# A change to a kernel

A Trainium2 kernel in raw Bass. Each change is traced through the code before it is run; then its result is given, and at the end why.

## The inputs

The reference program's inputs, by name, type and shape:

~~~text
L0_attn_x: float32 [8, 1024, 256]
L0_attn_conv1_w: float32 [1024, 1, 5]
L0_attn_conv1_b: float32 [1024]
L0_attn_conv2_w: float32 [256, 4, 5]
L0_attn_conv2_b: float32 [256]
L0_attn_ln0_g: float32 [256]
L0_attn_ln0_b: float32 [256]
L0_attn_Wq: float32 [4, 256, 256]
L0_attn_bq: float32 [4, 256]
L0_attn_Wk: float32 [4, 256, 256]
L0_attn_bk: float32 [4, 256]
L0_attn_Wv: float32 [4, 256, 256]
L0_attn_bv: float32 [4, 256]
L0_attn_lnA_g: float32 [4, 256]
L0_attn_lnA_b: float32 [4, 256]
L0_attn_W1: float32 [256, 1024]
L0_attn_b1: float32 [1024]
L0_attn_W2: float32 [1024, 256]
L0_attn_b2: float32 [256]
L0_attn_ln2_g: float32 [256]
L0_attn_ln2_b: float32 [256]
L0_ffn_fc1_A: float32 [64, 256, 64]
L0_ffn_fc1_B: float32 [64, 64, 1024]
L0_ffn_fc2_A: float32 [64, 1024, 64]
L0_ffn_fc2_B: float32 [64, 64, 256]
L0_ffn_fc1_logits: float32 [64]
L0_ffn_fc2_logits: float32 [64]
~~~

## The kernel

This version passes the check below. Parts that the changes do not touch are left out, as marked.

~~~python
import concourse.bass as bass
from concourse import mybir
from contextlib import ExitStack
F32 = mybir.dt.float32
F32R = mybir.dt.float32r
U32 = mybir.dt.uint32
I32 = mybir.dt.int32
ALU = mybir.AluOpType
ACT = mybir.ActivationFunctionType
P = 128
ENGINES = ("tensor", "vector", "scalar", "gpsimd", "sync")
class Stage:
    def __init__(self, nc, ctx, label):
        self.nc, self.ctx, self.label = nc, ctx, label
        self.queue = {e: [] for e in ENGINES}
# ... lines 16 to 18 left out
    def do(self, engine, make, done=None, after=(), dma=None, apart=False):
        if done is not None:
            if engine not in self.sem:
                self.sem[engine] = self.ctx.enter_context(self.nc.semaphore(f"{self.label}_{engine}"))
                self.count[engine] = 0
            self.count[engine] += 1
            assert done not in self.event, done
            self.event[done] = (engine, self.count[engine])
        if dma is not None:
            if dma not in self.dma_sem:
                tag = "_".join(str(x) for x in dma) if isinstance(dma, tuple) else dma
                self.dma_sem[dma] = self.ctx.enter_context(self.nc.semaphore(f"{self.label}_dma_{tag}"))
                self.dma_count[dma] = 0
                self.dma_engine[dma] = engine
            self.dma_count[dma] += 1
        apart = apart or engine in ("gpsimd", "sync")
        if apart and engine not in self.relay:
            self.relay[engine] = self.ctx.enter_context(self.nc.semaphore(f"{self.label}_relay_{engine}"))
        self.queue[engine].append((make, done, after, dma, apart))
# ... lines 38 to 41 left out
        engine, k = self.event[name]
        n = self.count[engine]
        return self.sem[engine], n, n * (1 - back) + k
    def credit(self, engine, eng):
        if engine in self.sem:
            eng.sem_inc(self.sem[engine], self.count[engine])
        for name, count in self.dma_count.items():
            if self.dma_engine[name] == engine:
                eng.sem_inc(self.dma_sem[name], 16 * count)
    def emit(self, engine, eng, iteration, where_is=None, ops=None):
        seen = {}
        for make, done, after, dma, apart in (self.queue[engine] if ops is None else ops):
            waited = False
            for item in after:
                if isinstance(item, At):
                    stage, name, where, back = item.stage, item.name, item.iteration, 0
                    if isinstance(where, str):
                        where = where_is[where]
                elif isinstance(item, LastUse):
                    stage, name, where, back = item.stage, item.banks.last[item.bank], where_is[item.iteration], 0
                elif isinstance(item, BankFree):
                    stage, name, where, back = self, item.banks.last[item.bank], iteration, 1
                elif isinstance(item, Prev):
                    stage, name, where, back = self, item.name, iteration, 1
                else:
                    stage, name, where, back = self, item, iteration, 0
                sem, per, const = stage.value(name, where, back)
                spot = (stage.label, id(sem), id(where))
                if seen.get(spot, -1) >= const:
                    continue
                seen[spot] = const
                eng.wait_ge(sem, where * per + const)
                waited = True
                if engine == "sync" and not isinstance(iteration, int):
                    eng.sem_inc(self.relay[engine], 1)
                    waited = False
            if waited and apart and not isinstance(iteration, int):
                eng.sem_inc(self.relay[engine], 1)
            inst = make(eng)
            if done is not None:
                inst.then_inc(self.sem[engine], 1)
            if dma is not None:
                inst.then_inc(self.dma_sem[dma], 16)
class Prev:
    def __init__(self, name):
        self.name = name
class At:
    def __init__(self, stage, name, iteration):
        self.stage, self.name, self.iteration = stage, name, iteration
class Banks:
    def __init__(self, tensors):
        self.tensors, self.turn, self.last = tensors, 0, {}
    def take(self, reader):
        b = self.turn % len(self.tensors)
        self.turn += 1
        free = self.last.get(b, None)
        self.last[b] = reader
        return self.tensors[b], (free if free is not None else BankFree(self, b))
class BankFree:
    def __init__(self, banks, bank):
        self.banks, self.bank = banks, bank
class LastUse:
    def __init__(self, stage, banks, bank, iteration):
        self.stage, self.banks, self.bank, self.iteration = stage, banks, bank, iteration
def mm(out, lhsT, rhs, start=True, stop=True):
    return lambda e: e.matmul(out, lhsT, rhs, start=start, stop=stop)
def mm3(parts):
    def make(e):
        for out, (wh, wl), (xh, xl), start, stop in parts:
            e.matmul(out, wh, xh, start=start, stop=False)
            e.matmul(out, wh, xl, start=False, stop=False)
# ... lines 113 to 119 stand in the diff
    MT = G // P
    CP = H // 32
    TILES = MT * S
    LANES = 2
    HB = 4
    xg = x.rearrange("b (g s) c -> b g s c", s=S)
    ctx = ExitStack()
    with ctx:
        sb = lambda n, s, d=F32: ctx.enter_context(nc.sbuf_tensor(n, s, d))
        pb = lambda n, s: ctx.enter_context(nc.psum_tensor(n, s, F32))
        band1 = sb("band1", [P, CP * HB * P])
        band1_hi = sb("band1_hi", [P, CP * HB, P], F32R)
        band1_lo = sb("band1_lo", [P, CP * HB, P], F32R)
        band2 = sb("band2", [P, CP * HB, 3, 32])
        bias1 = sb("bias1", [P, CP * HB])
        bias2 = sb("bias2", [P, CP])
        gain = sb("gain0", [P, H])
        shift = sb("shift0", [P, H])
        identity = sb("identityA", [P, P])
# ... lines 139 to 143 left out
        hidden = sb("hidden", [P, 2, HB, G + 2])
        convT = sb("convT", [P, 2, G])
        y = [sb(f"yA{l}", [P, TILES, H]) for l in range(LANES)]
        h = [sb(f"hA{l}", [P, TILES, H]) for l in range(LANES)]
        stats = sb("statsA", [P, LANES, TILES, 6])
        moments = sb("momentsA", [P, LANES, TILES, 2])
        var_eps = sb("var_epsA", [P, LANES, TILES])
        rstd = sb("rstdA", [P, LANES, TILES])
        xt_ps = [pb(f"xt_ps{i}", [P, 2, G]) for i in range(2)]
        hid_ps = [pb(f"hid_ps{i}", [P, 2, G]) for i in range(3)]
        conv_ps = pb("conv_ps", [P, 512])
        back_ps = [pb(f"back_ps{i}", [P, MT, P]) for i in range(2)]
        setup = Stage(nc, ctx, "convset")
        work = Stage(nc, ctx, "conv")
        tail = Stage(nc, ctx, "convtail")
        PARTS = 4
# ... lines 160 to 169 stand in the diff
        b1f = lambda t: t[:, :, :].rearrange("p b n -> p (b n)")
        for k in range(PARTS):
            cols = slice(k * width, (k + 1) * width)
            setup.do("vector", lambda e, c=cols: e.tensor_copy(b1f(band1_hi)[:, c], band1[:, c]), done=("hi", k),
                     after=[("band1", k)])
            setup.do("vector", lambda e, c=cols: e.tensor_tensor(
# ... lines 176 to 183 left out
        def load(l, reg):
# ... lines 185 to 187 left out
            def copy(p0, p1, mt, w0, w1, s0, g0):
                def make(e):
                    src = xg[bass.ds(b(e), 1), g0:g0 + p1 - p0, s0:s0 + w1 - w0, :]
# ... lines 191 to 209 left out
        def earlier(kind, n, ring):
            return [(kind, n - ring)] if n >= ring else [Prev((kind, n - ring + n_steps))]
        def to_channels(n):
# ... lines 213 to 228 left out
            flat = lambda t: t[:, :, :].rearrange("p a g -> p (a g)")
# ... lines 230 to 235 left out
        def conv1(n):
            l, cp = steps[n]
            r = n % 2
            for cg in range(2):
# ... lines 240 to 248 left out
                for j in range(2):
                    blk = 2 * cg + j
                    work.do("scalar", lambda e, j=j, blk=blk, bank=bank: e.activation(
# ... lines 252 to 254 left out
                        after=[("hid", k), At(setup, "bias1", 0)] + earlier("conv", n, 2))
        def conv2(n):
            l, cp = steps[n]
            r = n % 2
            for d in range(3):
                for blk in range(HB):
# ... lines 261 to 267 stand in the diff
        def to_tokens(n):
            l, cp = steps[n]
            r = n % 2
            bank = back_ps[r]
            for mt in range(MT):
                work.do("tensor", lambda e, mt=mt: e.transpose(bank[:, mt, :], convT[:, r, mt * P:(mt + 1) * P],
# ... lines 274 to 286 left out
        def finish(l):
            stage = (work, tail)[l]
            last = ("y", (l + 1) * CP - 1)
            return layernorm_pieces(
                stage, l, [y[l][:, t, :] for t in range(TILES)], [h[l][:, t, :] for t in range(TILES)],
                stats[:, l], moments[:, l], var_eps[:, l], rstd[:, l], minus_half, 1e-12, gain[:, :], shift[:, :],
                ready=[At(work, last, "same iteration") if l else last], free=[Prev(("h0", l))], done=("ln", l),
                first=[At(setup, "small", 0), At(setup, "half", 0)], step=TILES // 2)
        for l in range(LANES):
            def store(e, l=l):
                b = reg[e] * LANES + l
# ... lines 298 to 303 stand in the diff
        marks = []
        for n in range(n_steps + 3):
            if n < n_steps:
# ... lines 307 to 320 left out
        for piece in pieces:
            before = {e: len(tail.queue[e]) for e in ENGINES if e != "sync"}
            piece()
            parts.append({e: tail.queue[e][before[e]:] for e in before})
        (store_0,), (store_1,) = work.queue["sync"], tail.queue["sync"]
        loads = []
        for l in range(LANES):
# ... lines 328 to 333 stand in the diff
                def put(eng, stage, i, ops):
                    reg[eng] = i
                    stage.emit(name, eng, i, {"iteration before": i - 1, "same iteration": i}, ops)
                def steps(eng, i, first=False):
                    at = 0
                    for mark, part in zip(marks, parts):
                        put(eng, work, i, work.queue[name][at:mark[name]])
# ... lines 341 to 346 stand in the diff
                        put(eng, work, 0, loads[l])
                    put(eng, work, 1, loads[0])
                    put(eng, work, 0, [store_0])
                    put(eng, work, 1, loads[1])
                    with eng.Fori(1, trips - 1) as i:
                        put(eng, tail, i - 1, [store_1])
                        put(eng, work, i + 1, loads[0])
                        put(eng, work, i, [store_0])
                        put(eng, work, i + 1, loads[1])
                    put(eng, tail, trips - 2, [store_1])
                    put(eng, work, trips - 1, [store_0])
                    put(eng, tail, trips - 1, [store_1])
                    for stage, l in ((work, 0), (tail, 1)):
# ... lines 360 to 368 stand in the diff
                    steps(eng, 0, first=True)
                    with eng.Fori(1, trips) as i:
                        steps(eng, i)
                    for part in parts:
                        put(eng, tail, trips - 1, part[name])
# ... lines 374 to 376 left out
def attention_phase(nc, h_in, h_out, T, H, wqkv, rows, bq, bk, rope, tables):
    B = h_in.shape[0]
    L = wqkv.shape[0] - 1
    TILES = T // P
    DUOS = TILES // 2
    CB = H // P
    NH = 16
    HD = H // NH
    HB = P // HD
    LANES = 2
    TQ = 512
    QH = T // TQ
    BV, GAIN, SHIFT = range(3)
    ROWS = 3
    HT = TILES // QH
    ctx = ExitStack()
    with ctx:
        sb = lambda n, s, d=F32: ctx.enter_context(nc.sbuf_tensor(n, s, d))
        pb = lambda n, s: ctx.enter_context(nc.psum_tensor(n, s, F32))
# ... lines 396 to 402 left out
        cos_k = sb("cos_k", [P, TILES, H])
        sin_k = sb("sin_k", [P, TILES, H])
        cos_q = sb("cos_q", [P, CB, T])
        sin_q = sb("sin_q", [P, CB, T])
        identity = sb("identityB", [P, P])
# ... lines 408 to 410 left out
        ones = sb("onesB", [P, P])
# ... lines 412 to 427 left out
        G = sb("G", [P, CB, H + 1])
# ... lines 429 to 438 left out
        stats = sb("statsB", [P, TILES, 6])
        moments = sb("momentsB", [P, TILES, 2])
        var_eps = sb("var_epsB", [P, TILES])
        rstd = sb("rstdB", [P, TILES])
        banks = Banks([pb(f"bank{i}", [P, 512]) for i in range(5)])
        g_ps = [pb(f"g_ps{i}", [P, 512]) for i in range(CB)]
        m_ps = pb("m_ps", [P, 512])
        setup = Stage(nc, ctx, "attset")
        pair = Stage(nc, ctx, "attpair")
        lay = Stage(nc, ctx, "att")
        k_bank = {}
        reg = {}
        two = lambda a: a.unsqueeze(1).broadcast_to([P, 2, a.shape[-1]])
        w3 = wqkv.rearrange("l p (c n) -> l p c n", c=CB)
        for dst, src in ((identity, tables["eye"]), (bqs, bq), (bks, bk)):
            setup.do("scalar", lambda e, d=dst, s=src: e.dma_start(d[:, :], s), dma="first")
        setup.do("scalar", lambda e: e.dma_start(w_raw[:, :, :], w3[0, :, :, 0:2 * H]), dma="w0")
        for name, dst, src in (("cos_k", cos_k, rope["cos_k"]), ("sin_k", sin_k, rope["sin_k"]),
                               ("cos_q", cos_q, rope["cos_q"]), ("sin_q", sin_q, rope["sin_q"])):
            setup.do("scalar", lambda e, d=dst, s=src: e.dma_start(d[:, :, :].rearrange("p a b -> p (a b)"), s), dma=name)
        for dst, src in ((rot, tables["rot"]), (kv_mask, tables["kv_mask"]), (head_mask, tables["head_mask"])):
# ... lines 460 to 474 left out
        def row(which, at=0, n=H):
# ... lines 476 to 484 left out
        def split_h(s, half, stage=None, blocks=range(CB)):
# ... lines 486 to 509 left out
        def project(s, half, which, col, bias, dst, used, sums=None, small=()):
# ... lines 511 to 528 left out
        def keys(s, half, small=()):
# ... lines 530 to 562 left out
        def gram(s, u, small=()):
# ... lines 564 to 638 left out
        def outputs(s, u, small=(), adder="gpsimd"):
# ... lines 640 to 656 left out
        def moments_of(s, half):
            sl = slice(HT * half, HT * (half + 1))
            for t in range(HT * half, HT * (half + 1)):
                lay.do("vector", lambda e, t=t: e.bn_stats(stats[:, t, :], y[:, t, :]), done=("stats", s, t),
                       after=[("y", s, t // 2)])
            for t in range(HT * half, HT * (half + 1)):
                lay.do("vector", lambda e, t=t: e.bn_aggr(moments[:, t, :], stats[:, t, :]), done=("mom", s, t),
                       after=[("stats", s, t)], apart=True)
            lay.do("vector", lambda e: e.tensor_scalar(var_eps[:, sl], moments[:, sl, 1], 1e-12, None, ALU.add),
                   done=("var", s, half), after=[("mom", s, HT * (half + 1) - 1)])
            lay.do("gpsimd", lambda e: e.tensor_tensor(rstd[:, sl], var_eps[:, sl], minus_half[:, 0:HT], ALU.pow),
                   done=("rstd", s, half), after=[("var", s, half), At(setup, "half", 0)])
# ... lines 669 to 677 left out
        def finish_on_vector(s, half):
            tiles = range(HT * half, HT * (half + 1))
            for t in tiles:
                lay.do("vector", lambda e, t=t: e.scalar_tensor_tensor(
                    y[:, t, :], y[:, t, :], moments[:, t, 0:1], row(GAIN)(e), ALU.subtract, ALU.mult),
                    done=("centred", s, t), after=[("mom", s, t)])
            for t in tiles:
                lay.do("vector", lambda e, t=t: e.scalar_tensor_tensor(
                    h[s][:, t, 0:H], y[:, t, :], rstd[:, t:t + 1], row(SHIFT)(e), ALU.mult, ALU.add),
                    done=("ln", s, half) if t == tiles[-1] else ("ln_part", s, t),
                    after=[("rstd", s, half), ("centred", s, t), ("G", s, DUOS - 1)])
# ... lines 689 to 734 left out
        small = denominators(0)
# ... lines 736 to 766 left out
        small = denominators(1)
        outputs(0, 3, small, adder="vector")
        between(small, len(small))
        turned_kv(1)
        split_h(0, 0, blocks=range(1, CB))
        moments_of(0, 1)
# ... lines 773 to 786 stand in the diff
            def store(e, s=s):
                return e.dma_start(batch(e, h_out, s), h[s][:, :, 0:H])
            pair.do("sync", store, dma=("sent", s), after=[At(lay, ("ln", s, 1), "last layer")])
        with nc.Block() as block:
            def body(name):
                def emit_pair(eng, i, ops, layer=None):
                    where = {"pair": i, "last layer": i * L + (L - 1), "layer before": i * L - 1}
                    reg[eng] = (i, layer)
                    pair.emit(name, eng, i, where, ops)
                def layers(eng, i):
                    if lay.queue[name]:
# ... lines 798 to 800 left out
                def transfers(eng):
# ... lines 802 to 813 left out
                    for s in range(LANES):
                        sem, per, const = pair.value(("sent", s), 0)
                        eng.wait_ge(sem, (B // LANES - 1) * per + const)
                def program(eng):
# ... lines 818 to 823 left out
                    else:
                        with eng.Fori(0, B // LANES) as i:
                            emit_pair(eng, i, pair.queue[name])
                            layers(eng, i)
# ... lines 828 to 834 stand in the diff
    LANES = 2
    TOK = T // LANES
    TILES = TOK // P
    GEL = 5
    B2, GAIN, SHIFT = range(3)
    ctx = ExitStack()
    with ctx:
        sb = lambda n, s, d=F32: ctx.enter_context(nc.sbuf_tensor(n, s, d))
        split = lambda n, s: (sb(n + "_hi", s, F32R), sb(n + "_lo", s, F32R))
# ... lines 844 to 878 stand in the diff
            setup.do("sync", lambda e, src=src, w=w_in: e.dma_start(w, src), dma=("w", n))
# ... lines 880 to 885 stand in the diff
        h_rows = h_in.rearrange("b p (m f) -> b m p f", m=LANES)
        x_rows = x.rearrange("b (m p s) c -> b m p (s c)", m=LANES, p=P)
        o_rows = out.rearrange("b (m p s) c -> b m p (s c)", m=LANES, p=P)
        pick = lambda e, a, s: a[bass.ds(reg[e], 1), s].rearrange("a p f -> (a p) f")
        now = lambda name: At(ahead, name, "this batch")
        before = lambda name: At(work, name, "batch before")
# ... lines 892 to 898 left out
        def transposes(k, s):
            src = (hs, x1)[k][s]
# ... lines 901 to 1014 left out
        with nc.Block() as block:
            def body(name):
                def batch(eng, i, last=False):
                    reg[eng] = i
                    work.emit(name, eng, i, {"this batch": i}, work.queue[name][:mark[name]])
                    if not last:
                        reg[eng] = i + 1
                        ahead.emit(name, eng, i + 1, {"batch before": i})
# ... lines 1023 to 1032 stand in the diff
                        batch(eng, i)
                    batch(eng, B - 1, last=True)
                    if name == "sync":
                        for s in range(LANES):
                            sem, per, const = work.value(("out_sent", s), 0)
                            eng.wait_ge(sem, (B - 1) * per + const)
# ... lines 1039 to 1072 stand in the diff
        AT = (sb("AT_hi", [P, 2, 1024], F32R), sb("AT_lo", [P, 2, 1024], F32R))
# ... lines 1074 to 1118 stand in the diff
            A_d, B_d = comp[bases[f][0]], comp[bases[f][1]]
            d_in, d_out = A_d.shape[1], B_d.shape[2]
            MB = d_in // P
            NW = min(512, d_out)
            WA = min(512, d_in)
            A_BANKS = d_in // WA
# ... lines 1125 to 1127 left out
            def chosen_number(e, f, q, half):
                if (e, q, half) not in number:
                    number[e, q, half] = e.value_load(picks[0:1, bass.ds(reg[e] * 4 + (f * K + 2 * q + half), 1)],
                                                      min_val=0, max_val=N - 1)
                return number[e, q, half]
            def load_pair(f, q, stage, a_rows, B_d, MB, d_out):
                for half in range(2):
# ... lines 1135 to 1146 stand in the diff
                             after=[ready, free], apart=True)
                    stage.do("vector", lambda e: e.scalar_tensor_tensor(lo, src, weight(e), hi.bitcast(F32),
                                                                        ALU.mult, ALU.subtract), done=done_lo, after=[done_hi])
                else:
                    stage.do("scalar", lambda e: e.activation(hi, src, ACT.Copy), done=done_hi, after=[ready, free])
                    stage.do("vector", lambda e: e.tensor_tensor(lo, src, hi.bitcast(F32), ALU.subtract), done=done_lo,
                             after=[done_hi])
            def prepare(f, q, stage, MB, WA, A_BANKS, d_out, small_a, work):
                weight = lambda e: w_col[:, f, bass.ds(reg[e] * 2 + q, 1)]
                multiplied = Prev(("mm", 1)) if q else At(work, ("mm", 0), "before")
                for m in range(MB):
                    at = m * P
# ... lines 1159 to 1172 stand in the diff
                    for n in range(d_out // NW):
                        at = m * d_out + n * NW
                        parts.append((acc[at // 512][:, at % 512:at % 512 + NW],
# ... lines 1176 to 1189 left out
        for f, (hi, lo) in enumerate((up, down)):
            for i in range(4):
                cols = slice(i * 512, (i + 1) * 512)
                fl = lambda t: t[:, :, :].rearrange("p a b -> p (a b)")[:, cols]
                last = At(stages[f][0][1], ("mm", 1), K // 4 - 1)
# ... lines 1195 to 1200 left out
        def wait_for(eng, stage, name, iteration=0):
            sem, per, const = stage.value(name, iteration)
            eng.wait_ge(sem, iteration * per + const)
        with nc.Block() as block:
            def body(name):
                def group(eng, f, i, last=False):
                    (ahead, work), mark, _ = stages[f]
                    emit = lambda ops: (number.clear(), work.emit(name, eng, i, {"this": i}, ops))
                    reg[eng] = i
                    emit(work.queue[name][:mark[name]])
                    if not last:
                        reg[eng] = i + 1
                        number.clear()
                        ahead.emit(name, eng, i + 1, {"before": i})
# ... lines 1215 to 1222 stand in the diff
                        work.credit(name, eng)
# ... lines 1224 to 1249 stand in the diff
                        post[f].emit(name, eng, 0)
                return program
            for name in ENGINES:
                getattr_block(block, name)(body(name))
def layernorm_pieces(stage, key, ins, outs, stats, moments, var_eps, rstd, minus_half, eps, gain, shift,
# ... lines 1255 to 1290 left out
    steps = (measure, centre, apply) if gain is not None else (measure, apply)
    return [lambda f=f, a=a: f(a, min(a + step, n)) for f in steps for a in range(0, n, step)]
def fixed(operand, e):
    return operand(e) if callable(operand) else operand
def getattr_block(block, name):
# ... lines 1296 to 1306 stand in the diff
    x = f("x")
    H = x.shape[2]
    c1, c2 = f("conv1_w"), f("conv2_w")
    d = {"x": x}
    w1 = c1.reshape(H // 16, 2, 8, 4, 5)
    b1 = np.zeros((8, 2, 8, H // 16, 2, 4, 8, 4), c1.dtype)
# ... lines 1313 to 1318 left out
    w2 = c2.reshape(H // 8, 8, 4, 5)
# ... lines 1320 to 1328 left out
    bias1 = f("conv1_b").reshape(H // 8, 32).T
    d["bias1"] = np.ascontiguousarray(np.tile(bias1, (4, 1)))
    bias2 = f("conv2_b").reshape(H // 32, 4, 1, 8)
# ... lines 1332 to 1334 left out
    L, T = w.shape[0], x.shape[1]
# ... lines 1336 to 1340 left out
    inv = (np.float32(1) / np.float32(10000) ** (np.arange(0, H, 2, dtype=np.float32) / np.float32(H))).astype(np.float32)
# ... lines 1342 to 1345 left out
    rows = lambda a: np.ascontiguousarray(order(a).reshape(T // 128, 128, H).transpose(1, 0, 2).reshape(128, -1))
    cols = lambda a: np.ascontiguousarray(order(a).reshape(T, H).T.reshape(2, 128, T).transpose(1, 0, 2).reshape(128, -1))
# ... lines 1348 to 1362 left out
    logits = np.stack([g("fc1_logits"), g("fc2_logits")])
    d["logits"], d["logit_col"] = logits.reshape(1, -1), np.ascontiguousarray(logits.T)
    n = np.arange(64, dtype=np.float32)
    d["index"] = np.concatenate([n[:, None], np.tile(n[None, :32], (64, 1))], axis=1)
# ... lines 1367 to 1379 left out
    shape = inputs["L0_attn_x"].shape
    t["out"] = nc.dram_tensor("out_0", shape, _mybir.dt.float32, kind="ExternalOutput").ap()
    rows = (shape[0], 128, shape[1] * shape[2] // 128)
    t["h0"] = nc.dram_tensor("h0", rows, _mybir.dt.float32, kind="Internal").ap()
    t["h4"] = nc.dram_tensor("h4", rows, _mybir.dt.float32, kind="Internal").ap()
# ... lines 1385 to 1387 left out
~~~

## The check

Each version is built for the chip and then run in the instruction-level simulator with its race detector on. The run must end, and the outputs must be finite and agree with the reference within bounds. A version can fail by a data race, a semaphore race, a deadlock, NaN or inf, wrong values, a read of memory that it has not written, or a refusal by the build. The simulator fills memory that was never written with NaN and refuses most reads of bytes that still belong to an earlier tile.

## Change 1, to the kernel above

~~~diff
--- before.py
+++ after.py
@@ -113,7 +113,7 @@
             last = e.matmul(out, wl, xh, start=False, stop=stop)
         return last
     return make
-def conv_phase(nc, x, bands1, bands2, conv1_b, conv2_b, ln0, eye, h0):
+def conv_phase(nc, x, bands1, bands2, conv1_b, conv2_b, ln0, eye, h0, comp, tri, w_col, picks):
     B, N, H = x.shape
     S, W, TAPS_AHEAD = 4, 8, 2
     G = N // S
@@ -160,10 +160,14 @@
         width = CP * HB * P // PARTS
         setup.do("scalar", lambda e: e.dma_start(identity[:, :], eye), dma="identity")
         setup.do("scalar", lambda e: e.dma_start(bias1[:, :], conv1_b), dma="bias1")
-        for k in range(PARTS):
-            cols = slice(k * width, (k + 1) * width)
-            setup.do("scalar", lambda e, c=cols: e.dma_start(band1[:, c], bands1[:, c]), dma=("band1", k))
-        setup.do("scalar", lambda e: e.dma_start(band2[:, :, :, :].rearrange("p b d n -> p (b d n)"), bands2), dma="small")
+        half2 = CP * HB * 3 * 32 // 2
+        flat2 = band2[:, :, :, :].rearrange("p b d n -> p (b d n)")
+        for dst, src, n, k in ((band1, bands1, width, 0), (flat2, bands2, half2, 0), (band1, bands1, width, 1),
+                               (flat2, bands2, half2, 1), (band1, bands1, width, 2), (band1, bands1, width, 3)):
+            cols = slice(k * n, (k + 1) * n)
+            setup.do("scalar", lambda e, d=dst, s=src, c=cols: e.dma_start(d[:, c], s[:, c]),
+                     dma=("band1" if src is bands1 else "band2", k),
+                     after=[At(work, ("x", 0), 0)] if (dst is flat2 or k) else [])
         setup.do("scalar", lambda e: e.dma_start(bias2[:, :], conv2_b), dma="small")
         setup.do("scalar", lambda e: e.dma_start(gain[:, :], ln0[0:1, :].partition_broadcast(P)), dma="small")
         setup.do("scalar", lambda e: e.dma_start(shift[:, :], ln0[1:2, :].partition_broadcast(P)), dma="small")
@@ -261,7 +265,7 @@
                     work.do("tensor", mm(conv_ps[32 * blk:32 * blk + 32, 0:G], band2[:, 4 * cp + blk, d, :],
                                          hidden[:, r, blk, d:d + G], d == 0, d == 2),
                             done=("conv", n) if d == 2 and blk == HB - 1 else None,
-                            after=[("hidden", 2 * n + 1), At(setup, "small", 0), At(setup, "pad2", 0), At(setup, "pad3", 0)] + earlier("convT", n, 1))
+                            after=[("hidden", 2 * n + 1), At(setup, ("band2", 2 * cp // CP), 0), At(setup, "pad2", 0), At(setup, "pad3", 0)] + earlier("convT", n, 1))
             work.do("vector", lambda e: e.tensor_scalar(convT[:, r, :], conv_ps[:, 0:G], bias2[:, cp:cp + 1], None,
                                                         ALU.add),
                     done=("convT", n), after=[("conv", n), At(setup, "small", 0)] + earlier("back", n, 2))
@@ -298,6 +302,8 @@
                 return e.dma_start(h0[bass.ds(b, 1), :, :].rearrange("a p f -> (a p) f"),
                                    h[l][:, :, :].rearrange("p t c -> p (t c)"))
             (work, tail)[l].do("sync", store, dma=("h0", l), after=[("ln", l)])
+        ranks = rank_stage(nc, ctx, comp, tri, w_col, picks, back_ps[0][:, :, :].rearrange("p a b -> p (a b)"),
+                           back_ps[1][:, :, :].rearrange("p a b -> p (a b)"))
         reg = {}
         pieces = finish(0)
         pieces.insert(4, lambda: None)
@@ -328,6 +334,10 @@
             work.queue["sync"] = []
             load(l, reg)
             loads.append(work.queue["sync"])
+        splits = setup.queue["vector"]
+        band_splits = []
+        for k in range(1, PARTS):
+            band_splits += [splits[2 * k:2 * k + 2], []]
         trips = B // LANES
         with nc.Block() as block:
             def body(name):
@@ -341,6 +351,8 @@
                         at = mark[name]
                         if not first:
                             put(eng, tail, i - 1, part[name])
+                        elif name == "vector":
+                            put(eng, setup, 0, band_splits.pop(0) if band_splits else [])
                     put(eng, work, i, work.queue[name][at:])
                 def transfers(eng):
                     for l in range(LANES):
@@ -360,9 +372,13 @@
                         sem, per, const = stage.value(("h0", l), 0)
                         eng.wait_ge(sem, (trips - 1) * per + const)
                 def program(eng):
-                    for stage in (setup, work, tail):
+                    for stage in (setup, work, tail, ranks):
                         stage.credit(name, eng)
-                    setup.emit(name, eng, 0)
+                    early = {"vector": 2, "scalar": 3}.get(name, len(setup.queue[name]))
+                    put(eng, setup, 0, setup.queue[name][:early])
+                    put(eng, ranks, 0, ranks.queue[name])
+                    if name == "scalar":
+                        put(eng, setup, 0, setup.queue[name][early:])
                     if name == "sync":
                         transfers(eng)
                         return
@@ -773,14 +789,14 @@
         finish_on_vector(0, 1)
         outputs(1, 0)
         outputs(1, 1)
-        moments_of(1, 0)
         outputs(1, 2, adder="vector")
         outputs(1, 3, adder="vector")
         split_h(0, 1)
+        moments_of(1, 0)
+        moments_of(1, 1)
         normalise(1, 0)
+        finish_on_vector(1, 1)
         affine(1, 0)
-        moments_of(1, 1)
-        finish_on_vector(1, 1)
         for half in range(QH):
             split_h(0, half, pair)
         for s in range(LANES):
@@ -828,7 +844,7 @@
                 return program
             for name in ENGINES:
                 getattr_block(block, name)(body(name))
-def ffn_phase(nc, x, h_in, out, w1, b1, w2, rows2, comp, eye, tri):
+def ffn_phase(nc, x, h_in, out, w1, b1, w2, rows2, comp, eye, w_col, picks):
     B, T, H = x.shape
     F = w1.shape[1] // (H // P)
     CB, FB = H // P, F // P
@@ -844,35 +860,18 @@
         up = [split("up0", [P, CB, F]), split("up1", [P, CB, F])]
         down = [split("down0", [P, FB, H]), split("down1", [P, FB, H])]
         identity = sb("identityC", [P, P])
-        compose_phase(nc, up[1], down[1], comp, identity, eye, tri)
-        pb = lambda n, s: ctx.enter_context(nc.psum_tensor(n, s, F32))
         b1s = sb("b1s", [P, FB])
         vec = sb("vecC", [P, 3 * H])
         minus_half = sb("minus_halfC", [P, TILES])
-        hs = [sb(f"hC{s}", [P, TILES, H]) for s in range(LANES)]
         x_both = sb("xC", [P, LANES, TILES, H])
-        xs = [x_both[:, s, :, :] for s in range(LANES)]
-        y = [sb(f"yC{s}", [P, TILES, H]) for s in range(LANES)]
-        x1 = [sb(f"x1{s}", [P, TILES, H]) for s in range(LANES)]
-        aT = [split(f"aT{s}", [P, CB, TOK]) for s in range(LANES)]
-        act = [split(f"act{s}", [P, FB, TOK]) for s in range(LANES)]
         gel = sb("gel", [P, GEL, TOK])
         zero = sb("zeroC", [P, 512], F32R)
-        stats = sb("statsC", [P, LANES, TILES, 6])
-        moments = sb("momentsC", [P, LANES, TILES, 2])
-        var_eps = sb("var_epsC", [P, LANES, TILES])
-        rstd = sb("rstdC", [P, LANES, TILES])
-        turn = [pb(f"turn{i}", [P, TOK]) for i in range(CB)]
-        banks = Banks([pb(f"bankC{i}", [P, 512]) for i in range(6)])
         setup = Stage(nc, ctx, "ffnset")
-        ahead = Stage(nc, ctx, "ffnahead")
-        work = Stage(nc, ctx, "ffn")
-        reg = {}
+        flat = lambda t: t[:, :, :].rearrange("p a b -> p (a b)")
         setup.do("scalar", lambda e: e.dma_start(b1s[:, :], b1), dma="consts")
         setup.do("scalar", lambda e: e.dma_start(vec[:, :], rows2.partition_broadcast(P)), dma="consts")
         setup.do("gpsimd", lambda e: e.memset(minus_half[:, :], -0.5), done="half")
         setup.do("gpsimd", lambda e: e.memset(zero[:, :].bitcast(F32), 0.0), done="zero")
-        flat = lambda t: t[:, :, :].rearrange("p a b -> p (a b)")
         for n, (src, (hi, lo)) in enumerate(((w1, up[0]), (w2, down[0]))):
             w_in = (gel[:, :, :].rearrange("p a b -> p (a b)"), x_both[:, :, :, :].rearrange("p s a b -> p (s a b)"))[n]
             w_in = w_in[:, 0:src.shape[1]]
@@ -880,6 +879,23 @@
             setup.do("scalar", lambda e, d=flat(hi), w=w_in: e.activation(d, w, ACT.Copy), done=("w_hi", n), after=[("w", n)])
             setup.do("vector", lambda e, d=flat(lo), g=flat(hi), w=w_in: e.tensor_tensor(d, w, g.bitcast(F32), ALU.subtract),
                      done=("w_lo", n), after=[("w_hi", n)])
+        compose_phase(nc, up[1], down[1], comp, identity, eye, w_col, picks, setup)
+        pb = lambda n, s: ctx.enter_context(nc.psum_tensor(n, s, F32))
+        hs = [sb(f"hC{s}", [P, TILES, H]) for s in range(LANES)]
+        xs = [x_both[:, s, :, :] for s in range(LANES)]
+        y = [sb(f"yC{s}", [P, TILES, H]) for s in range(LANES)]
+        x1 = [sb(f"x1{s}", [P, TILES, H]) for s in range(LANES)]
+        aT = [split(f"aT{s}", [P, CB, TOK]) for s in range(LANES)]
+        act = [split(f"act{s}", [P, FB, TOK]) for s in range(LANES)]
+        stats = sb("statsC", [P, LANES, TILES, 6])
+        moments = sb("momentsC", [P, LANES, TILES, 2])
+        var_eps = sb("var_epsC", [P, LANES, TILES])
+        rstd = sb("rstdC", [P, LANES, TILES])
+        turn = [pb(f"turn{i}", [P, TOK]) for i in range(CB)]
+        banks = Banks([pb(f"bankC{i}", [P, 512]) for i in range(6)])
+        ahead = Stage(nc, ctx, "ffnahead")
+        work = Stage(nc, ctx, "ffn")
+        reg = {}
         weights = [At(setup, ("w_lo", 1), 0)]
         consts = [At(setup, "consts", 0), At(setup, "half", 0)]
         vrow = lambda k: vec[:, k * H:(k + 1) * H]
@@ -1023,10 +1039,8 @@
                         reg[eng] = i
                     work.emit(name, eng, i, {"this batch": i}, work.queue[name][mark[name]:])
                 def program(eng):
-                    setup.credit(name, eng)
                     ahead.credit(name, eng)
                     work.credit(name, eng)
-                    setup.emit(name, eng, 0)
                     reg[eng] = 0
                     ahead.emit(name, eng, 0, {"batch before": -1})
                     with eng.Fori(0, B - 1) as i:
@@ -1039,34 +1053,74 @@
                 return program
             for name in ENGINES:
                 getattr_block(block, name)(body(name))
-def compose_phase(nc, up, down, comp, identity, eye, tri):
-    logits, bases, R = comp["logits"], (("A1", "B1"), ("A2", "B2")), 64
-    N = 64
-    K = 32
+def rank_stage(nc, ctx, comp, tri, w_col, picks, rows_ps, picks_ps):
+    logits = comp["logits"]
+    N = logits.shape[1] // 2
+    K = picks.shape[1] // 2
+    R = P // 2
+    sb = lambda n, s, d=F32: ctx.enter_context(nc.sbuf_tensor(n, s, d))
+    row = sb("logit_row", [N, 2, N])
+    col = sb("logit_col", [N, 2])
+    before = sb("before", [N, N])
+    index = sb("index", [N, 1 + K])
+    more = sb("more", [N, 2, N])
+    same = sb("same", [N, 2, N])
+    rank = sb("rank", [N, 2])
+    top = sb("top", [N, 2])
+    expo = sb("expo", [N, 2])
+    chosen = sb("chosen", [N, 2])
+    onesN = sb("onesN", [N, P])
+    weight = sb("weight", [N, 2, P])
+    place = sb("place", [N, 2, K])
+    inv_sum = sb("inv_sum", [P, 2])
+    total = sb("total", [P, 2])
+    w_row = sb("w_row", [P, 2, K])
+    pre = Stage(nc, ctx, "rank")
+    pre.do("scalar", lambda e: e.dma_start(row[:, :, :].rearrange("n a b -> n (a b)"), logits.partition_broadcast(N)), dma="in")
+    pre.do("scalar", lambda e: e.dma_start(col[:, :], comp["logit_col"]), dma="in")
+    pre.do("scalar", lambda e: e.dma_start(before[:, :], tri), dma="in")
+    pre.do("scalar", lambda e: e.dma_start(index[:, :], comp["index"]), dma="in")
+    pre.do("gpsimd", lambda e: e.memset(onesN[:, :], 1.0), done="ones")
+    V = lambda make, done=None, after=(): pre.do("vector", make, done=done, after=after)
+    for f in range(2):
+        V(lambda e, f=f: e.tensor_scalar(more[:, f, :], row[:, f, :], col[:, f:f + 1], None, ALU.is_gt), ("more", f), ["in"])
+        V(lambda e, f=f: e.scalar_tensor_tensor(same[:, f, :], row[:, f, :], col[:, f:f + 1], before[:, :],
+                                                ALU.is_equal, ALU.mult), ("same", f), [])
+    X = mybir.AxisListType.X
+    V(lambda e: e.tensor_tensor(more[:, :, :], more[:, :, :], same[:, :, :], ALU.add), "both", [("same", 1)])
+    V(lambda e: e.tensor_reduce(rank[:, :], more[:, :, :], X, ALU.add), "rank", ["both"])
+    V(lambda e: e.tensor_reduce(top[:, :], row[:, :, :], X, ALU.max), "top", [])
+    V(lambda e: e.tensor_scalar(chosen[:, :], rank[:, :], float(K), None, ALU.is_lt), "chosen", ["rank"])
+    V(lambda e: e.tensor_tensor(expo[:, :], col[:, :], top[:, :], ALU.subtract), "less_top", ["top"])
+    pre.do("scalar", lambda e: e.activation(expo[:, :], expo[:, :], ACT.Exp), done="exp", after=["less_top"])
+    V(lambda e: e.tensor_tensor(expo[:, :], expo[:, :], chosen[:, :], ALU.mult), "kept", ["exp", "chosen"])
+    for f in range(2):
+        V(lambda e, f=f: e.tensor_scalar(weight[:, f, :], onesN[:, :], expo[:, f:f + 1], None, ALU.mult), ("weight", f), ["kept", "ones"])
+        V(lambda e, f=f: e.tensor_scalar(place[:, f, :], index[:, 1:1 + K], rank[:, f:f + 1], None, ALU.is_equal), ("place", f), ["in"])
+    for f in range(2):
+        pre.do("tensor", mm(rows_ps[:, f * K:(f + 1) * K], weight[:, f, :], place[:, f, :]), done=("w_row", f),
+               after=[("place", 1)])
+        pre.do("tensor", mm(picks_ps[0:1, f * K:(f + 1) * K], index[:, 0:1], place[:, f, :]), done=("pick", f),
+               after=[])
+    V(lambda e: e.tensor_copy(w_row[:, :, :].rearrange("p a b -> p (a b)"), rows_ps[:, 0:2 * K]), "w_row", [("pick", 1)])
+    V(lambda e: e.tensor_copy(picks[:, :], picks_ps[0:1, 0:2 * K]), "picks", [])
+    V(lambda e: e.tensor_reduce(total[:, :], w_row[:, :, :], X, ALU.add), "total", ["w_row"])
+    V(lambda e: e.reciprocal(inv_sum[:, :], total[:, :]), "inv", ["total"])
+    for f in range(2):
+        for half in range(2):
+            rows = slice(R * half, R * half + R)
+            V(lambda e, f=f, half=half, rows=rows: e.tensor_scalar(
+                w_col[rows, f, :], w_row[rows, f, :].rearrange("p (a two) -> p a two", two=2)[:, :, half],
+                inv_sum[rows, f:f + 1], None, ALU.mult), ("w_col", f, half), ["inv"])
+    return pre
+def compose_phase(nc, up, down, comp, identity, eye, w_col, picks, setup):
+    bases = (("A1", "B1"), ("A2", "B2"))
+    N, _, R = comp["A1"].shape
+    K = picks.shape[1] // 2
     ctx = ExitStack()
     with ctx:
         sb = lambda n, s, d=F32: ctx.enter_context(nc.sbuf_tensor(n, s, d))
         pb = lambda n, s: ctx.enter_context(nc.psum_tensor(n, s, F32))
-        row = sb("logit_row", [N, 2, N])
-        col = sb("logit_col", [N, 2])
-        before = sb("before", [N, N])
-        index = sb("index", [N, 1 + K])
-        more = sb("more", [N, 2, N])
-        same = sb("same", [N, 2, N])
-        rank2 = sb("rank2", [N, 2, 2])
-        rank = sb("rank", [N, 2])
-        top = sb("top", [N, 2])
-        expo = sb("expo", [N, 2])
-        chosen = sb("chosen", [N, 2])
-        onesN = sb("onesN", [N, P])
-        weight = sb("weight", [N, 2, P])
-        place = sb("place", [N, 2, K])
-        inv_sum = sb("inv_sum", [P, 2])
-        total = sb("total", [P, 2])
-        w_row = sb("w_row", [P, 2, K])
-        w_col = sb("w_col", [P, 2, K // 2])
-        picks_f = sb("picks_f", [1, 2 * K])
-        picks = sb("picks", [1, 2 * K], I32)
         zero = sb("zero", [P, 512], F32R)
         A = sb("Abuf", [P, 2, 8, 2, R])
         Bm = sb("Bbuf", [P, 2, 1024])
@@ -1074,45 +1128,9 @@
         Bs = (sb("Bs_hi", [P, 2, 1024], F32R), sb("Bs_lo", [P, 2, 1024], F32R))
         acc = [pb(f"acc{i}", [P, 512]) for i in range(4)]
         t_ps = [pb(f"t_ps{i}", [P, 512]) for i in range(4)]
-        pre = Stage(nc, ctx, "rank")
-        pre.do("sync", lambda e: e.dma_start(row[:, :, :].rearrange("n a b -> n (a b)"), logits.partition_broadcast(N)), dma="in")
-        pre.do("sync", lambda e: e.dma_start(col[:, :], comp["logit_col"]), dma="in")
-        pre.do("sync", lambda e: e.dma_start(before[:, :], tri), dma="in")
-        pre.do("sync", lambda e: e.dma_start(index[:, :], comp["index"]), dma="in")
-        pre.do("sync", lambda e: e.dma_start(identity[:, :], eye), dma="in")
-        pre.do("gpsimd", lambda e: e.memset(onesN[:, :], 1.0), done="ones")
-        pre.do("gpsimd", lambda e: e.memset(zero[:, :].bitcast(F32), 0.0), done="zero")
-        V = lambda make, done=None, after=(): pre.do("vector", make, done=done, after=after)
-        for f in range(2):
-            V(lambda e, f=f: e.tensor_scalar(more[:, f, :], row[:, f, :], col[:, f:f + 1], None, ALU.is_gt), ("more", f), ["in"])
-            V(lambda e, f=f: e.scalar_tensor_tensor(same[:, f, :], row[:, f, :], col[:, f:f + 1], before[:, :],
-                                                    ALU.is_equal, ALU.mult), ("same", f), [])
-        X = mybir.AxisListType.X
-        V(lambda e: e.tensor_tensor(more[:, :, :], more[:, :, :], same[:, :, :], ALU.add), "both", [("same", 1)])
-        V(lambda e: e.tensor_reduce(rank[:, :], more[:, :, :], X, ALU.add), "rank", ["both"])
-        V(lambda e: e.tensor_reduce(top[:, :], row[:, :, :], X, ALU.max), "top", [])
-        V(lambda e: e.tensor_scalar(chosen[:, :], rank[:, :], float(K), None, ALU.is_lt), "chosen", ["rank"])
-        V(lambda e: e.tensor_tensor(expo[:, :], col[:, :], top[:, :], ALU.subtract), "less_top", ["top"])
-        pre.do("scalar", lambda e: e.activation(expo[:, :], expo[:, :], ACT.Exp), done="exp", after=["less_top"])
-        V(lambda e: e.tensor_tensor(expo[:, :], expo[:, :], chosen[:, :], ALU.mult), "kept", ["exp", "chosen"])
-        for f in range(2):
-            V(lambda e, f=f: e.tensor_scalar(weight[:, f, :], onesN[:, :], expo[:, f:f + 1], None, ALU.mult), ("weight", f), ["kept", "ones"])
-            V(lambda e, f=f: e.tensor_scalar(place[:, f, :], index[:, 1:1 + K], rank[:, f:f + 1], None, ALU.is_equal), ("place", f), ["in"])
-        for f in range(2):
-            pre.do("tensor", mm(t_ps[0][:, f * K:(f + 1) * K], weight[:, f, :], place[:, f, :]), done=("w_row", f),
-                   after=[("place", 1)])
-            pre.do("tensor", mm(t_ps[1][0:1, f * K:(f + 1) * K], index[:, 0:1], place[:, f, :]), done=("pick", f),
-                   after=[])
-        V(lambda e: e.tensor_copy(w_row[:, :, :].rearrange("p a b -> p (a b)"), t_ps[0][:, 0:2 * K]), "w_row", [("pick", 1)])
-        V(lambda e: e.tensor_copy(picks[:, :], t_ps[1][0:1, 0:2 * K]), "picks", [])
-        V(lambda e: e.tensor_reduce(total[:, :], w_row[:, :, :], X, ALU.add), "total", ["w_row"])
-        V(lambda e: e.reciprocal(inv_sum[:, :], total[:, :]), "inv", ["total"])
-        for f in range(2):
-            for half in range(2):
-                rows = slice(R * half, R * half + R)
-                V(lambda e, f=f, half=half, rows=rows: e.tensor_scalar(
-                    w_col[rows, f, :], w_row[rows, f, :].rearrange("p (a two) -> p a two", two=2)[:, :, half],
-                    inv_sum[rows, f:f + 1], None, ALU.mult), ("w_col", f, half), ["inv"])
+        start = Stage(nc, ctx, "compstart")
+        start.do("scalar", lambda e: e.dma_start(identity[:, :], eye), dma="identity")
+        start.do("gpsimd", lambda e: e.memset(zero[:, :].bitcast(F32), 0.0), done="zero")
         reg, number = {}, {}
         stages = []
         for f in range(2):
@@ -1135,12 +1153,13 @@
                     def load_a(e, half=half):
                         k = chosen_number(e, f, q, half)
                         return e.dma_start(A[:, q, 0:MB, half, :], a_rows[bass.ds(k, 1)].rearrange("a p o r -> (a p) o r"))
+                    stage.do("sync", load_a, dma=("A", q), after=[Prev(("AT_ps", q))])
+                for half in range(2):
                     def load_b(e, half=half):
                         k = chosen_number(e, f, q, half)
                         return e.dma_start(Bm[R * half:R * half + R, q, 0:d_out],
                                            B_d[bass.ds(k, 1)].rearrange("a r n -> (a r) n"))
-                    for load in (load_a, load_b):
-                        stage.do("sync", load, dma=("AB", q), after=[Prev(("AT_ps", q)), Prev(("B_lo", q))])
+                    stage.do("sync", load_b, dma=("B", q), after=[Prev(("B_lo", q))])
             def split_with(stage, weight, hi, lo, src, done_hi, done_lo, ready, free):
                 if weight:
                     stage.do("scalar", lambda e: e.activation(hi, src, ACT.Copy, scale=weight(e)), done=done_hi,
@@ -1159,14 +1178,14 @@
                     stage.do("tensor", lambda e, m=m, at=at: e.transpose(
                         t_ps[2 * q + at // 512][:, at % 512:at % 512 + P], A[:, q, m, :, :].rearrange("p h r -> p (h r)"),
                         identity[:, :]), done=("AT_ps", q) if m == MB - 1 else None,
-                        after=[("AB", q), Prev(("AT_lo", q, A_BANKS - 1))])
+                        after=[("A", q), Prev(("AT_lo", q, A_BANKS - 1))])
                 for i in range(A_BANKS):
                     hi, lo = (t[:, q, i * WA:(i + 1) * WA] for t in AT)
                     split_with(stage, weight if small_a else None, hi, lo, t_ps[2 * q + i][:, 0:WA],
                                ("AT_hi", q, i), ("AT_lo", q, i), ("AT_ps", q), multiplied)
                 hi, lo = (t[:, q, 0:d_out] for t in Bs)
                 split_with(stage, None if small_a else weight, hi, lo, Bm[:, q, 0:d_out],
-                           ("B_hi", q), ("B_lo", q), ("AB", q), multiplied)
+                           ("B_hi", q), ("B_lo", q), ("B", q), multiplied)
             def multiply(q, MB, NW, A_BANKS, d_out, slots):
                 parts = []
                 for m in range(MB):
@@ -1215,8 +1234,9 @@
                         reg[eng] = i
                     emit(work.queue[name][mark[name]:])
                 def program(eng):
-                    pre.credit(name, eng)
-                    pre.emit(name, eng, 0)
+                    for stage in (start, setup):
+                        stage.credit(name, eng)
+                    start.emit(name, eng, 0)
                     for f in range(2):
                         (ahead, work), mark, _ = stages[f]
                         ahead.credit(name, eng)
@@ -1224,26 +1244,23 @@
                         post[f].credit(name, eng)
                         if name == "tensor":
                             if f == 0:
-                                wait_for(eng, pre, "zero")
-                                wait_for(eng, pre, "picks")
+                                wait_for(eng, start, "zero")
+                                wait_for(eng, start, "identity")
                             else:
                                 wait_for(eng, post[0], ("lo", 3))
                             for i in range(4):
                                 eng.matmul(acc[i][:, :], zero[:, 0:P], zero[:, :], start=True, stop=False)
-                        if name in ("scalar", "vector"):
-                            wait_for(eng, pre, ("w_col", 1, 1))
                         if name == "scalar" and f == 1:
                             wait_for(eng, stages[0][0][1], ("mm", 1), K // 4 - 1)
-                        if name == "sync":
-                            wait_for(eng, pre, "picks")
-                            if f == 1:
-                                (ahead0, work0), _, banks0 = stages[0]
-                                for q, stage in enumerate((ahead0, work0)):
-                                    wait_for(eng, stage, ("AT_ps", q), K // 4 - 1)
-                                    wait_for(eng, stage, ("B_lo", q), K // 4 - 1)
+                        if name == "sync" and f == 1:
+                            for q, stage in enumerate(stages[0][0]):
+                                wait_for(eng, stage, ("AT_ps", q), K // 4 - 1)
+                                wait_for(eng, stage, ("B_lo", q), K // 4 - 1)
                         reg[eng] = 0
                         number.clear()
                         ahead.emit(name, eng, 0, {"before": -1})
+                        is_load = lambda op: op[3] is not None
+                        setup.emit(name, eng, 0, ops=[op for op in setup.queue[name] if is_load(op) == (f == 0)])
                         with eng.Fori(0, K // 4 - 1) as i:
                             group(eng, f, i)
                         group(eng, f, K // 4 - 1, last=True)
@@ -1296,11 +1313,14 @@
     return {"tensor": block.tensor, "vector": block.vector, "scalar": block.scalar,
             "gpsimd": block.gpsimd, "sync": block.sync}[name]
 def build(nc, t):
-    conv_phase(nc, t["x"], t["bands1"], t["bands2"], t["bias1"], t["bias2"], t["ln0"], t["eye"], t["h0"])
-    attention_phase(nc, t["h0"], t["h4"], t["x"].shape[1], t["x"].shape[2], t["wqkv"], t["rows"], t["bq"], t["bk"],
-                    {n: t[n] for n in ("cos_k", "sin_k", "cos_q", "sin_q")}, t)
     comp = {n: t[n] for n in ("logits", "logit_col", "index", "A1", "B1", "A2", "B2")}
-    ffn_phase(nc, t["x"], t["h4"], t["out"], t["w1"], t["b1"], t["w2"], t["rows2"], comp, t["eye"], t["tri"])
+    K = comp["index"].shape[1] - 1
+    with nc.sbuf_tensor("w_col", [P, 2, K // 2], F32) as w_col, nc.sbuf_tensor("picks", [1, 2 * K], I32) as picks:
+        conv_phase(nc, t["x"], t["bands1"], t["bands2"], t["bias1"], t["bias2"], t["ln0"], t["eye"], t["h0"],
+                   comp, t["tri"], w_col, picks)
+        attention_phase(nc, t["h0"], t["h4"], t["x"].shape[1], t["x"].shape[2], t["wqkv"], t["rows"], t["bq"], t["bk"],
+                        {n: t[n] for n in ("cos_k", "sin_k", "cos_q", "sin_q")}, t)
+        ffn_phase(nc, t["x"], t["h4"], t["out"], t["w1"], t["b1"], t["w2"], t["rows2"], comp, t["eye"], w_col, picks)
 def layout(inputs):
     import numpy as np
     f = lambda n: np.ascontiguousarray(inputs["L0_attn_" + n])
~~~

### Trace

1. Hunks in order.
 - `conv_phase` signature: four new arguments.
 - conv setup: `band2` is cut in two DMAs on `("band2", k)`, interleaved with `band1`. All but `band1` part 0 wait for `At(work, ("x", 0), 0)`.
 - `conv2`: waits for `("band2", 2 * cp // CP)` in place of `"small"`.
 - `rank_stage`: now runs in the conv block, on PSUM `back_ps[0]` and `back_ps[1]`.
 - vector band splits 1..3 move into `steps(first=True)`.
 - conv `program`: `early` slices, then ranks, then the rest.
 - attention: lane 1's `moments_of`, `normalise`, `finish_on_vector`, `affine` are reordered.
 - ffn: setup buffers and the weight split move ahead of `compose_phase`, and setup is emitted inside it.
 - compose: ranking removed, `start` stage added, semaphore `("AB", q)` split into `("A", q)` and `("B", q)`.
 - `build`: `w_col` and `picks` are allocated outside all phases.

2. `band2` halves. Taking H = 256, `CP` = 8 and `CP * HB` = 32 blocks, so each half holds 16. `conv2` reads block `4 * cp + blk`: cp 3 reads up to 15, cp 4 starts at 16. `2 * cp // CP` is 0 for cp 0..3 and 1 for 4..7. The index matches.

3. Scalar order in conv. The first three entries are identity, bias1 and `band1` part 0. Then come the four "in" DMAs and the Exp, then the rest behind x lane 0. Could this cycle? Exp needs vector's "less_top". Vector first runs two splits needing only `("band1", 0)`, then needs "in", issued before Exp. The x load is on sync, which has no printed wait on scalar's later work; iteration-0 `Prev` waits are met by `credit`. No cycle is found in the printed lines.

4. Band splits. `splits[2 * k:2 * k + 2]` for k = 1..3 gives entries 2..7, popped with empty spacers, six pops. `finish` with `step=TILES // 2` returns three functions times two ranges, six pieces for the tail. All three splits go out. Where marks fall, and whether setup's vector queue has more than eight entries, is in lines left out.

5. Rank stage on `back_ps`. Tensor waits for `("place", 1)`, the last of weight and place on vector, so earlier counts are covered. Each matmul is a one-instruction group. Vector's `w_row` copy waits for `("pick", 1)`, the last matmul; the picks copy follows it. Does the first `to_tokens` overwrite banks still being read? "inv" waits for "total", whose count is above that of "picks", so vector has passed both copies before `convT` 0, which `to_tokens(0)` transposes. Its wait line is left out, but the data dependence goes through `convT`. This closes as far as printed.

6. Shapes: `K = picks.shape[1] // 2` = 32, `N` = 128 // 2 = 64, `w_col` [P, 2, 16]. The `(a two)` view of 32 columns gives 16. The 64 PSUM columns fit in `MT * P` = 256.

7. `w_col` and `picks` cross two blocks. Their removed waits (`wait_for(eng, pre, ...)`) are replaced by the ends of two `nc.Block`s. Phases already reuse on-chip memory across that boundary, and the two tensors are held by the outer `with`, so nothing else takes their bytes.

8. Compose loads. A waits for `Prev(("AT_ps", q))`, set after the last transpose reading `A`. B waits for `Prev(("B_lo", q))`; `B_lo` comes after `B_hi`, so both readers of `Bm` are done. Each semaphore counts two DMAs, 32 per trip. At trip 0 `credit` meets the `Prev`. At a middle trip the next A load is issued only after tensor has passed its A wait, so a later DMA cannot fill an earlier count. The same holds for B through scalar. This heeds the Trainium skill's DMA page on two DMAs in flight sharing a semaphore: both must reach the full total of 32.

9. ffn setup inside compose. `op[3]` is the DMA tag: loads go out at f = 0, the rest at f = 1. Each operation is emitted once. `w_hi` waits for `("w", n)`, started one phase earlier, and setup is credited once. `start` loads identity and zeroes `zero`; tensor waits for both. SBUF is about 64 KiB of weights, 24 of setup buffers and 50 of compose, far below the limit.

10. Attention order. Old order: `moments_of(1, 0)`, outputs, `split_h(0, 1)`, `normalise(1, 0)`, `affine(1, 0)`, `moments_of(1, 1)`, `finish_on_vector(1, 1)`. New order: both `moments_of`, then `normalise(1, 0)`, `finish_on_vector(1, 1)`, `affine(1, 0)`. Each bn_stats waits for its own `("y", s, t // 2)`, so the moments are safe. `finish_on_vector` waits for its own "mom", "rstd" and "G".

11. Who reads all of `h[1]`? The store is `e.dma_start(batch(e, h_out, s), h[s][:, :, 0:H])`, covering both halves. Its only wait is `after=[At(lay, ("ln", s, 1), "last layer")]`. There is no wait for half 0. What ordered half 0 for it?

12. The body of `affine` is left out, but it finishes half 0 with free-axis rows, on vector or gpsimd.
 - If on vector: in the old order `("ln", 1, 1)` had a higher vector count than `affine(1, 0)`, so the count wait covered half 0. Now `affine(1, 0)` is queued after it, with a higher count that the store does not wait for.
 - If on gpsimd: in the old order `rstd` of (1, 1), a gpsimd operation from `moments_of(1, 1)`, was queued after `affine(1, 0)`. `finish_on_vector(1, 1)` waits for `("rstd", s, half)`, whose gpsimd count covered affine. Now that rstd is queued before affine, and the chain is gone.

13. Does another wait repair it? The printed waits of `finish_on_vector` are "mom", "rstd", "centred" and "G"; none names `("ln", 1, 0)`. In the last layer, `value` for `("ln", 1, 1)` gives a constant reached before affine finishes. Pair 0, a middle pair and the last pair behave alike: sync may issue the store while affine still writes tiles 0..HT-1 of `h[1]`. Lane 0 keeps `finish_on_vector(0, 1)` where it was.

14. Weighing. The conv, ranking and compose moves close on their printed waits; the marks and bodies left out remain small risks. The lane 1 store against `affine(1, 0)` is unordered under either plausible engine for affine, on every pair, and a race detector needs no unlucky timing to report it. The forecast is a data race on `h[1]`, half 0, between affine's write and the store's read. The remaining doubt is the unseen body of `affine`.

Verdict before the run: it fails with a data race (chance of passing: 14 in 100).

### Result

The version failed with a data race.

~~~text
RaceCondition: Single-core race (core 0)
WRITE(hB1) without proper synchronization with prior op READ(hB1) that updates attpair_dma_sent_1 to 32, but this WRITE only waited on attpair_dma_sent_1 >= 16. The prior op is SDMA packets on HWDGE queue of SP (qSPDynamicHW) engines 0,1,2,3,4,5,6,7,8,9,10,11,12,13,14,15 (#84 on engine 0).
Prior Instruction I-4690 :  SP DMACopy out=[dt.float32@h4_set:R[SP_tmp_4688][[256, 1024], [1, 1], [1, 256]], R64[SP_bcreg1_lo:SP_bcreg1_hi]] in=[dt.float32@hB1_set:[[2056, 128], [257, 8], [1, 256]], R64[SP_bcreg1_lo:SP_bcreg1_hi]] queue=qSPDynamicHW mode=Copy oob_is_err=True cce_op=AluOpType.bypass single_packet=False ant_dge_precooked=False  update:S[attpair_dma_sent_1]+=16
Current Instruction I-4579 :  PL TensorTensor out=[dt.float32@hB1_set:[[2056, 128], [257, 2], [1, 256]]] in=[dt.float32@yB_set:[[2048, 128], [1, 512]], dt.float32@vec_set:R[Pool_tmp_4535][[3072, 128], [0, 2], [1, 256]]] op=AluOpType.add  update:S[att_gpsimd]++1
~~~

## Trying a fix

Steps 11 to 13 found this: the prior op is lane 1's store reading hB1, raising attpair_dma_sent_1 to 32, and the current PL TensorTensor is likely affine(1, 0). The >= 16 is only the credited level. The store needs half 0's completion too; waiting there keeps the new order.

~~~diff
--- before.py
+++ after.py
@@ -803,5 +803,6 @@
             def store(e, s=s):
                 return e.dma_start(batch(e, h_out, s), h[s][:, :, 0:H])
-            pair.do("sync", store, dma=("sent", s), after=[At(lay, ("ln", s, 1), "last layer")])
+            pair.do("sync", store, dma=("sent", s),
+                    after=[At(lay, ("ln", s, half), "last layer") for half in range(QH)])
         with nc.Block() as block:
             def body(name):
~~~

The store now waits for both halves of h[s], whichever engine finishes each, so the Pool write precedes its read. Nothing printed in the finishing of a lane waits for its own store, so no cycle is expected. The main risk is the name: the left-out affine likely marks its last write ("ln", s, 0), as finish_on_vector does for its half. A left-out reader of half 0 that leaned on the old order could show next. Chance of passing: 79 in 100.

The patched version passed the check.

The run confirms that waiting for both halves cures the fault, and that the left-out code records `("ln", s, 0)`, a name the try had guessed; the patched version was not run on a chip. The added order for lane 1 is needed. For lane 0, whose order the change left alone, the extra wait is likely redundant, and no run tested it alone. No part of the change is given up, and no printed line calls for another mend.

## Why change 1 failed

The deciding rule is that the reader of a whole buffer needs every write that it is to see ordered before the read. The message shows a Pool write to `hB1` that is not ordered against the store's read, and the printed store waits for half 1 only. Before the change, Pool's queue order protected half 0, as step 12's gpsimd branch has it. A chip would be harmed: the Trainium skill's architecture page calls unsynchronised access to the same memory a real hazard, and the store could send half-finished tiles.

The trace in hindsight. The forecast before the first run was right. Step 11 asked who reads all of `h[1]`, and step 12's gpsimd branch gave the chain that the change broke; the message settles the engine as Pool, so its vector branch is not the case. Step 12 rested on the left-out body of `affine`, step 4 on left-out lines for its "six pieces for the tail", and step 3 on them for the x load. Recounted, step 8's 32 per trip and step 6's 64 columns hold. The patched version passes with the conv and compose moves unchanged, so the doubts left in steps 3, 4 and 5 did not fail this check.

To carry over. When work is reordered across queues, look for a reader of a whole buffer that waits on one part's event only, and check whether the other part was covered merely by queue order behind another engine's operation.
